# A change to a kernel

A Trainium2 kernel in raw Bass. Each change is traced through the code before it is run; then its result is given, and at the end why.

## The inputs

The reference program's inputs, by name, type and shape:

~~~text
L0_attn_x: float32 [8, 512, 256]
L0_attn_in_proj_w: float32 [256, 1024]
L0_attn_conv_w: float32 [512, 1, 4]
L0_attn_conv_b: float32 [512]
L0_attn_x_proj_w: float32 [512, 160]
L0_attn_dt_proj_w: float32 [128, 512]
L0_attn_dt_proj_b: float32 [512]
L0_attn_out_proj_w: float32 [512, 256]
L0_attn_A_log: float32 [512, 16]
L0_attn_D_param: float32 [512]
L0_ffn_ln1_w: float32 [256]
L0_ffn_ln2_w: float32 [256]
L0_ffn_Wq: float32 [256, 256]
L0_ffn_Wk: float32 [256, 256]
L0_ffn_Wv: float32 [256, 256]
L0_ffn_Wo: float32 [256, 256]
L0_ffn_A: float32 [256, 16]
L0_ffn_B: float32 [16, 1024]
L0_ffn_W_in_base: float32 [1024, 256]
L0_ffn_W_up_base: float32 [1024, 256]
L0_ffn_W_down: float32 [256, 1024]
L1_attn_Wq: float32 [256, 128]
L1_attn_Wk: float32 [256, 128]
L1_attn_Wv: float32 [256, 256]
L1_attn_Wgk1: float32 [256, 16]
L1_attn_Wgk2: float32 [16, 128]
L1_attn_bgk2: float32 [128]
L1_attn_Wg: float32 [256, 256]
L1_attn_g_norm_weight: float32 [64]
L1_attn_Wo: float32 [256, 256]
L1_ffn_router_w: float32 [32, 256]
L1_ffn_gate_w: float32 [32, 96, 256]
L1_ffn_up_w: float32 [32, 96, 256]
L1_ffn_down_w: float32 [32, 256, 96]
~~~

## The kernel

This version passes the check below. Parts that the changes do not touch are left out, as marked.

~~~python
from contextlib import ExitStack
import numpy as np
import concourse.bass as bass
from concourse import mybir
F32 = mybir.dt.float32
BF16 = mybir.dt.bfloat16
ALU = mybir.AluOpType
ACT = mybir.ActivationFunctionType
AX = mybir.AxisListType
P = 128
BATCH, SEQ, HID = 8, 512, 256
NT = SEQ // P
NF = HID // P
INTER, NSTATE, DTRANK, KCONV = 512, 16, 128, 4
NCT = INTER // P
NSSM = DTRANK + 2 * NSTATE
HEADS, HD, RANK, FFN = 16, 16, 16, 1024
# ... lines 18 to 23 left out
NFT = FFN // P
NMT = EXPERTS * EI // P
# ... lines 26 to 31 stand in the diff
    ("ln1", NF), ("ln2", NF),
    ("wq", NF * NQT * P), ("wk", NF * NQT * P), ("wv", NF * HID), ("mod_a", NF * RANK),
# ... lines 34 to 56 left out
class Ring:
    def __init__(self, sem, name, banks, jobs):
        self.banks, self.jobs = banks, jobs
        self.index = {key: j for j, (key, _) in enumerate(jobs)}
        self.ready = Signal(sem(name + "_ready"), len(jobs))
        self.freed = {}
        for e in ("act", "dve"):
            n = sum(1 for _, c in jobs if c == e)
# ... lines 65 to 67 left out
        for _, e in jobs:
# ... lines 69 to 90 left out
def rest_jobs():
# ... lines 92 to 101 left out
    for f in range(NFT):
# ... lines 103 to 107 left out
    jobs += [("dS", c, "dve") for c in range(NCHUNK - 1)] + [("AT", t, "dve") for t in range(NT)]
# ... lines 109 to 111 left out
    for f in range(NFT, NWT):
        jobs += [("gate", f, "act"), ("up", f, "dve"), ("share", f, "dve")]
    return [((name, i), e) for name, i, e in jobs]
def scan_jobs():
    jobs = [("T", c, "act") for c in range(NF)] + [("hid", c, "act") for c in range(NCT)]
    jobs += [("gate", c, "act") for c in range(NCT)] + [("ssm", i, "act") for i in range(2)]
# ... lines 118 to 120 left out
def build(nc, counted, x, w, wt, mod_b, wo, g_gk2, g_norm, out):
    with ExitStack() as ctx:
# ... lines 123 to 181 left out
        bcT = sb("bcT", SEQ, parts=2 * NSTATE)
        xn = drive_all[:, 0:NT * HID].rearrange("p (t d) -> p t d", t=NT)
        ssm = decay_all[:, 0:NT * NSSM].rearrange("p (t n) -> p t n", t=NT)
# ... lines 185 to 198 left out
        NSLOT = 3
        wslot = sb("wslot", NSLOT * WT)[:, :].rearrange("p (s n) -> p s n", s=NSLOT)
        R = sb("rest", 20 * SEQ)
# ... lines 202 to 255 left out
        bc_in = [Signal(sem(f"bc_in{i}"), 16 * NSTATE // 4) for i in range(2)]
        pair_used = Signal(sem("pair_used"), NSTATE // 2, primed=True)
        NU = NSTATE // 2 * NCT
# ... lines 259 to 262 left out
        w_in = [Signal(sem(f"w_in{i}"), 16 * len(range(i, NWT, NSLOT))) for i in range(NSLOT)]
# ... lines 264 to 268 left out
        sv = Steps(sem("scan_dve_steps"), "scan_v", counted)
        sp_ = Steps(sem("scan_pool_steps"), "scan_p", counted)
        sa = Steps(sem("scan_act_steps"), "scan_a", counted)
        rv = Steps(sem("rest_dve_steps"), "rest_v", counted)
        rp = Steps(sem("rest_pool_steps"), "rest_p", counted)
        ra = Steps(sem("rest_act_steps"), "rest_a", counted)
        mark = {}
        bc_dram = nc.dram_tensor("bc_dram", [2 * NSTATE, SEQ], F32).ap()
# ... lines 277 to 284 left out
        def _(sp):
            sp.sem_inc(out_stored.sem, out_stored.per)
            sp.dma_start(res[:, :], w).then_inc(weights_in, 16)
            sp.dma_start(modb[:, :], mod_b).then_inc(weights_in, 16)
            sp.dma_start(gk2[:, :], g_gk2).then_inc(weights_in, 16)
            sp.dma_start(gnorm[:, :], g_norm.partition_broadcast(P)).then_inc(weights_in, 16)
# ... lines 291 to 314 stand in the diff
            g = nc.gpsimd
            k = [0]
# ... lines 317 to 346 left out
            def power(steps, turn, out_, in_, scale, eps, n):
                s = steps.step(g.tensor_scalar(out_, in_, scale, eps, ALU.mult, ALU.add).then_inc(steps.sem, 1))
# ... lines 349 to 354 stand in the diff
                pool.wait_ge(sv.sem, sv.named(turn, "a_ss"))
                apart(pool)
                s = sp_.step(g.tensor_scalar(a_ss[:, 0:NT], a_ss[:, 0:NT], 1.0 / DTRANK, 1e-6, ALU.mult, ALU.add).then_inc(sp_.sem, 1))
# ... lines 358 to 364 stand in the diff
                    s1 = sp_.step(g.tensor_scalar(dt[:, c], sp_exp[:, c], 1.0, -1.0, ALU.add, ALU.add).then_inc(sp_.sem, 1))
                    pool.wait_ge(sa.sem, sa.named(turn, f"sp_log{c}"))
                    pool.wait_ge(sp_.sem, sp_.at(turn, s1))
                    s = sp_.step(g.tensor_tensor(dt[:, c], sp_log[:, c], dt[:, c], ALU.subtract).then_inc(sp_.sem, 1))
                    pool.wait_ge(sp_.sem, sp_.at(turn, s))
# ... lines 370 to 380 stand in the diff
                        g.tensor_tensor(yacc[:, c], drive[:, slot, 0], drive[:, slot, 1], ALU.add).then_inc(unit_added.sem, 1)
                    else:
# ... lines 383 to 390 stand in the diff
                marked("rs0", s)
                pool.wait_ge(rp.sem, rp.at(turn, s))
                s = rp.step(g.tensor_tensor(rs2[:, :], rs[:, :], rs[:, :], ALU.mult).then_inc(rp.sem, 1))
                pool.wait_ge(rp.sem, rp.at(turn, s))
                s = rp.step(g.tensor_tensor(rs2[:, :], rs2[:, :], mv[:, :, 1], ALU.mult).then_inc(rp.sem, 1))
# ... lines 396 to 409 stand in the diff
                pool.wait_ge(ra.sem, ra.named(turn, "g_log"))
                pool.wait_ge(rp.sem, rp.at(turn, s))
                s = rp.step(g.tensor_tensor(cs, g_log, cs, ALU.subtract).then_inc(rp.sem, 1))
                pool.wait_ge(rp.sem, rp.at(turn, s))
# ... lines 414 to 420 stand in the diff
                    rows = slice(h * GK, (h + 1) * GK)
                    s = rp.step(g.tensor_copy(qbd[rows, :, h, :], gq[rows, :].rearrange("p (c i) -> p c i", c=NCHUNK)).then_inc(rp.sem, 1))
                    pool.wait_ge(rp.sem, rp.at(turn, s))
                    apart(pool)
                marked("qbd", s)
                pool.wait_ge(B.freed_sem(("gg", 1)), B.freed_at(turn, ("gg", 1)))
# ... lines 427 to 446 stand in the diff
            act.sem_inc(A.freed["act"].sem, A.freed["act"].per)
            act.sem_inc(B.freed["act"].sem, B.freed["act"].per)
# ... lines 449 to 454 left out
            def empty(ring, turn, key, dst, func=ACT.Copy, src=None, **kw):
                act.wait_ge(ring.ready.sem, ring.filled_at(turn, key))
# ... lines 457 to 475 stand in the diff
                    src = b[:, :].rearrange("p (t n) -> p t n", t=2)[:, :, 0:NSSM]
# ... lines 477 to 498 stand in the diff
                    for n in range(2):
# ... lines 500 to 507 stand in the diff
                    a.activation(xT[:, c], b[:, :], ACT.Identity, scale=ln1[:, c:c + 1])
# ... lines 509 to 515 stand in the diff
                        width = (i // HEADS + 1) * P
                        if i >= NPS:
# ... lines 518 to 521 left out
                    if i >= 2 and i % 2 == 0:
                        j = i - 2
                        width = (j // HEADS + 1) * P
# ... lines 525 to 542 stand in the diff
                empty(B, turn, ("low", 0), lowT[0:RANK, :], src=lambda b: b[0:RANK, :])
                act.wait_ge(B.ready.sem, B.filled_at(turn, ("gk", 0)))
                b = B.bank(("gk", 0))
                s = ra.step(a.activation(g_abs, b[:, :], ACT.Abs, bias=g_bias).then_inc(ra.sem, 1))
                a.activation(g_relu, b[:, :], ACT.Relu, bias=g_nbias[:, :], scale=-1.0).then_inc(B.freed_sem(("gk", 0)), 1)
                act.wait_ge(ra.sem, ra.at(turn, s))
                s = marked("g_exp", ra.step(a.activation(g_abs, g_abs, ACT.Exp, scale=-1.0).then_inc(ra.sem, 1)))
                empty(B, turn, ("gq", 0), gq)
                empty(B, turn, ("gkey", 0), gkey)
                act.wait_ge(ra.sem, ra.at(turn, s))
                marked("g_log", ra.step(a.activation(g_log, g_abs, ACT.Ln, bias=1.0).then_inc(ra.sem, 1)))
# ... lines 554 to 598 stand in the diff
            for signal in (A.freed["dve"], B.freed["dve"], d_free, xa_free, pair_used, inner_ready):
                dve.sem_inc(signal.sem, signal.per)
# ... lines 601 to 614 left out
            def normalise(steps, turn, dst, src, mv_, r, s):
                dve.wait_ge(steps.sem, steps.at(turn, s))
                for t in range(NT):
# ... lines 618 to 630 stand in the diff
                    for k in range(1, KCONV):
# ... lines 632 to 638 stand in the diff
                marked("a_ss", s)
                dve.wait_ge(sp_.sem, sp_.named(turn, "a_rr"))
                dve.wait_ge(A.freed_sem(("ssm", 1)), A.freed_at(turn, ("ssm", 1)))
                s = sv.step(d.tensor_tensor(ssm[:, :, 0:DTRANK], ssm[:, :, 0:DTRANK], bc2(a_ss[:, 0:NT], DTRANK), ALU.mult).then_inc(sv.sem, 1))
# ... lines 643 to 656 stand in the diff
                    if unit >= 2:
                        dve.wait_ge(unit_added.sem, unit_added.at(turn, unit - 1))
# ... lines 659 to 688 stand in the diff
                    s = rv.step(d.tensor_tensor(xb[:, t], xb[:, t], D[i][:, :].rearrange("p (t n) -> p t n", t=2), ALU.add).then_inc(rv.sem, 1))
                dve.wait_ge(rv.sem, rv.at(turn, s))
# ... lines 691 to 696 stand in the diff
                s = normalise(rv, turn, nrm, xa, mv, rs, s)
                dve.wait_ge(rv.sem, rv.at(turn, s))
# ... lines 699 to 701 left out
                dve.sem_inc(xa_free.sem, 1)
                dve.wait_ge(rp.sem, rp.named(turn, "rs2"))
# ... lines 704 to 710 stand in the diff
                    d.tensor_copy(kT[:, i], b[:, :]).then_inc(B.freed_sem(("k", i)), 1)
                for i in range(2):
# ... lines 713 to 719 stand in the diff
                    dve.wait_ge(pv_done.sem, pv_done.at(turn, (t + 1) * HEADS))
                    s = rv.step(d.reciprocal(prob_sum[:, h], prob_sum[:, h]).then_inc(rv.sem, 1))
# ... lines 722 to 726 left out
                for i in range(n + 2):
# ... lines 728 to 733 left out
                    if i >= 2 and i % 2 == 1:
# ... lines 735 to 738 left out
                        dve.wait_ge(B.ready.sem, B.filled_at(turn, ("PT", j)))
                        b = B.bank(("PT", j))
# ... lines 741 to 756 stand in the diff
                    dve.wait_ge(B.freed_sem(("gate", f)), B.freed_at(turn, ("gate", f)))
                    dve.wait_ge(down_done.sem, down_done.at(turn, f - 1))
                    s = rv.step(d.tensor_tensor(inner[:, f % 2], act_gate[:, f % 2], b[:, :], ALU.mult).then_inc(rv.sem, 1))
# ... lines 760 to 772 stand in the diff
                dve.wait_ge(rv.sem, rv.at(turn, s))
                last = cs[:, CHUNK - 1:SEQ:CHUNK]
# ... lines 775 to 780 left out
                dve.wait_ge(ra.sem, ra.named(turn, "e_kg"))
# ... lines 782 to 784 left out
                s = rv.step(d.tensor_tensor(kg, gkey, e_kg, ALU.mult).then_inc(rv.sem, 1))
                dve.wait_ge(ra.sem, ra.named(turn, "g_dec"))
# ... lines 787 to 793 stand in the diff
                    ins = d.tensor_tensor(state[:, c + 1], b[:, 0:GHV], blockdiag[:, :], ALU.mult)
                    ins.then_inc(B.freed_sem(("dS", c)), 1)
# ... lines 796 to 799 left out
                marked("states", s)
                for t in range(NT):
# ... lines 802 to 808 stand in the diff
                marked("g_ss", s)
                dve.wait_ge(rp.sem, rp.named(turn, "g_rr"))
                for t in range(NT):
                    dve.wait_ge(B.freed_sem(("GO", t)), B.freed_at(turn, ("GO", t)))
                    s = rv.step(d.tensor_tensor(go[:, t].rearrange("p (h n) -> p h n", h=GH), go[:, t].rearrange("p (h n) -> p h n", h=GH), bc2(g_ss[:, t * GH:(t + 1) * GH], GV), ALU.mult).then_inc(rv.sem, 1))
# ... lines 814 to 820 stand in the diff
                    t = slice(2 * i, 2 * i + 2)
                    d.tensor_tensor(xb[:, t], xb[:, t], b[:, :].rearrange("p (t n) -> p t n", t=2), ALU.add).then_inc(B.freed_sem(("gout", i)), 1)
                dve.wait_ge(B.freed_sem(("gout", 1)), B.freed_at(turn, ("gout", 1)))
# ... lines 824 to 830 stand in the diff
                top, need, total, v4 = (small[:, i * NT:(i + 1) * NT] for i in (0, 1, 2, 3))
# ... lines 832 to 838 left out
                dve.wait_ge(ra.sem, ra.named(turn, "rt_e"))
# ... lines 840 to 870 left out
                s = rv.step(d.tensor_copy(share_mid, shareT).then_inc(rv.sem, 1))
# ... lines 872 to 878 stand in the diff
                    dve.wait_ge(B.freed_sem(("gate", f)), B.freed_at(turn, ("gate", f)))
# ... lines 880 to 885 left out
                    s = rv.step(d.tensor_tensor(inner[:, f % 2], act_gate[:, f % 2], b[:, :], ALU.mult).then_inc(rv.sem, 1))
# ... lines 887 to 901 stand in the diff
            pe.sem_inc(down_done.sem, down_done.per)
# ... lines 903 to 929 left out
            def token_product(ring, turn, name, src, weights, width, parts):
                for i in range(2):
                    pe.wait_ge(ring.last_sem((name, i)), ring.last_at(turn, (name, i)))
                    b = ring.bank((name, i))
                    for j in range(2):
                        t = 2 * i + j
                        for c in range(parts):
                            m = t_.matmul(b[:, j * 256:j * 256 + width], src[:, c, t * P:(t + 1) * P], weights[:, c],
# ... lines 938 to 963 stand in the diff
                pe.wait_ge(inner_ready.sem, inner_ready.at(turn, f + 1))
                slot = wslot[:, f % NSLOT]
# ... lines 966 to 969 left out
            def mlp_tile(turn, f, src, extra):
                pe.wait_ge(w_in[f % NSLOT].sem, w_in[f % NSLOT].at(turn, 16 * (f // NSLOT + 1)))
                slot = wslot[:, f % NSLOT]
# ... lines 973 to 975 left out
            def rest_part(turn):
# ... lines 977 to 980 left out
                    product(B, turn, ("q", i), [(wq[:, c, i * P:(i + 1) * P], xT[:, c]) for c in range(NF)])
# ... lines 982 to 988 stand in the diff
                for i in range(n + 3):
# ... lines 990 to 1001 left out
                    if i >= 3:
# ... lines 1003 to 1007 left out
                        for k in range(t + 1):
# ... lines 1009 to 1028 stand in the diff
                product(B, turn, ("low", 0), [(g_gk1[:, c], xT[:, c]) for c in range(NF)], rows=RANK)
                pe.wait_ge(B.freed_sem(("low", 0)), B.freed_at(turn, ("low", 0)))
                product(B, turn, ("gk", 0), [(gk2[:, :], lowT[0:RANK, :])])
                product(B, turn, ("gq", 0), [(g_q[:, c], xT[:, c]) for c in range(NF)])
# ... lines 1033 to 1039 stand in the diff
                for c in range(NCHUNK - 1):
                    half = slice((c % 2) * CHUNK, (c % 2 + 1) * CHUNK)
                    product(B, turn, ("dS", c), [(kd_tok[half, c // 2], gv[half, c // 2])], cols=slice(0, GHV))
                pe.wait_ge(rp.sem, rp.named(turn, "qbd"))
                for t in range(NT):
                    pe.wait_ge(B.last_sem(("AT", t)), B.last_at(turn, ("AT", t)))
                    b = B.bank(("AT", t))
                    for j in range(2):
                        c = 2 * t + j
# ... lines 1049 to 1055 stand in the diff
                    pe.wait_ge(B.last_sem(("GO", t)), B.last_at(turn, ("GO", t)))
                    b = B.bank(("GO", t))
                    apart(pe)
                    for j in range(2):
                        c, half = 2 * t + j, slice(j * CHUNK, (j + 1) * CHUNK)
                        if c:
                            t_.matmul(b[half, 0:GHV], gq[:, c * CHUNK:(c + 1) * CHUNK], state[:, c], start=True, stop=False)
                        for h in range(GH):
# ... lines 1064 to 1075 stand in the diff
                pe.wait_ge(B.last_sem(("rt", 0)), B.last_at(turn, ("rt", 0)))
                b = B.bank(("rt", 0))
                for t in range(NT):
                    for c in range(NF):
# ... lines 1080 to 1086 stand in the diff
                for f in range(NFT, NWT + 1):
                    if f < NWT:
                        mlp_tile(turn, f, xT, [])
                        m = f - NFT
# ... lines 1091 to 1102 stand in the diff
def kernel(**inputs):
    import concourse.bacc as _bacc
# ... lines 1105 to 1123 left out
    w = np.concatenate([packed[n] for n, _ in RESIDENT], axis=1)
# ... lines 1125 to 1137 left out
    for _ in range(2):
        nc = _bacc.Bacc("TRN2", target_bir_lowering=False, num_devices=1)
        args = {k: nc.dram_tensor(k, v.shape, mybir.dt.from_np(v.dtype), kind="ExternalInput").ap() for k, v in arrays.items()}
        args["out"] = nc.dram_tensor("out", (BATCH, SEQ, HID), F32, kind="ExternalOutput").ap()
# ... lines 1142 to 1144 left out
~~~

## The check

Each version is built for the chip and then run in the instruction-level simulator with its race detector on. The run must end, and the outputs must be finite and agree with the reference within bounds. A version can fail by a data race, a semaphore race, a deadlock, NaN or inf, wrong values, a read of memory that it has not written, or a refusal by the build. The simulator fills memory that was never written with NaN and refuses most reads of bytes that still belong to an earlier tile. The race detector takes semaphore waits and drains, with what follows from them, as order. Queue order serves between TensorE's matmuls and transposes, except in the row-tile case below; on another engine it does not order a compute instruction's write after an earlier compute instruction's read, whatever the distance. It also counts as data races, when nothing orders them, two engines on one PSUM bank and 32-partition quadrant, reads included; two matmuls from different row tiles of one tiling mode into one bank and quadrant; and two Pool instructions in which different Q7 cores both read or both write the same 16 partitions, the cores being counted from each operand's start partition. A wait on an engine's compute instruction covers its earlier compute instructions. Most reads of SBUF or PSUM bytes last written under another tensor's name are refused, padding included.

## Change 1, to the kernel above

~~~diff
--- before.py
+++ after.py
@@ -26,6 +26,21 @@
 NWT = NFT + NMT
 WT = 2 * NF * P + HID
 MASKED = -3.0e38
+ATT, MLP, MLP_END, GLA, MOE, TURN_END = 22, 152, 202, 204, 240, 372
+AT = {"ln": 3, "in": 8, "conv": 14, "u": 36, "ssm": 42, "dtn": 54, "dt": 68, "units": 100, "out": 336, "end": 346}
+def att(i):
+    return ATT + 1.9 * (i + 1)
+def mlp(f):
+    return MLP + 6 * (f + 1) if f < NFT else MOE + 5.4 * (f - NFT + 1)
+def unit_at(unit):
+    return AT["units"] + (AT["out"] - 6 - AT["units"]) * unit / (NSTATE // 2 * NCT)
+def weave(rest, scan):
+    start = next(scan)
+    for position in rest:
+        while start is not None and start <= position:
+            start = next(scan, None)
+    while start is not None:
+        start = next(scan, None)
 RESIDENT = [
     ("m_in", NF * 2 * INTER), ("m_x", NCT * NSSM), ("m_dt", INTER), ("m_out", NCT * HID),
     ("conv_w", NCT * KCONV), ("conv_b", NCT), ("dt_b", NCT), ("a_log", NCT * NSTATE), ("skip", NCT),
@@ -291,24 +306,32 @@
             sp.dma_start(area(0, SEQ).rearrange("p (c n) -> p c n", c=NF),
                          wo.rearrange("(c p) n -> p c n", p=P)).then_inc(weights_in, 16)
             def scan_in(turn):
+                yield 0
                 sp.wait_ge(xa_free.sem, xa_free.at(turn, 0))
                 sp.dma_start(xa, x[bass.ds(turn, 1)].rearrange("b (t p) d -> p (b t) d", p=P)).then_inc(x_in.sem, 16)
+                yield AT["dtn"] + 3
                 sp.wait_ge(A.freed_sem(("bcT", 0)), A.freed_at(turn, ("bcT", 0)))
                 sp.dma_start(bc_dram, bcT[:, :]).then_inc(bc_out.sem, 16)
                 sp.wait_ge(bc_out.sem, bc_out.at(turn, 16))
                 for pair in range(NSTATE // 2):
+                    yield unit_at(NCT * (pair - 1)) + 4 if pair > 1 else AT["dtn"] + 3
                     sp.wait_ge(pair_used.sem, pair_used.at(turn, pair - 1))
                     rows = bc_dram.rearrange("(g n) t -> g n t", g=2)[:, 2 * pair:2 * pair + 2, :]
                     sp.dma_start(bc[:, pair % 2], rows.partition_broadcast(P)).then_inc(bc_in[pair % 2].sem, 16)
             def rest_io(turn):
                 for f in range(NWT):
+                    yield mlp(f - NSLOT) if f >= NFT + NSLOT or NSLOT <= f < NFT else MLP_END if f >= NFT else 1
                     sp.wait_ge(down_done.sem, down_done.at(turn, f - NSLOT + 1 if f >= NSLOT else max(g for g in range(NWT) if g % NSLOT == f) + 1 - NWT))
                     sp.dma_start(wslot[:, f % NSLOT, :], wt[f]).then_inc(w_in[f % NSLOT].sem, 16)
+                yield TURN_END - 5
                 sp.wait_ge(rv.sem, rv.named(turn, "x_out"))
                 sp.dma_start(out[bass.ds(turn, 1)].rearrange("b (t p) d -> p (b t) d", p=P), xb).then_inc(out_stored.sem, 16)
-            with sp.Fori(0, BATCH) as turn:
-                scan_in(turn)
-                rest_io(turn)
+            for _ in scan_in(0):
+                pass
+            with sp.Fori(0, BATCH - 1) as turn:
+                weave(rest_io(turn), scan_in(turn + 1))
+            for _ in rest_io(BATCH - 1):
+                pass
             sp.wait_ge(out_stored.sem, out_stored.at(BATCH - 1, 16))
         @block.gpsimd
         def _(pool):
@@ -349,6 +372,8 @@
                 pool.wait_ge(steps.sem, steps.at(turn, s))
                 return steps.step(g.tensor_tensor(out_, out_, minus_half[:, 0:n], ALU.pow).then_inc(steps.sem, 1))
             def scan_part(turn):
+                sp_.n = 0
+                yield AT["ln"]
                 pool.wait_ge(sv.sem, sv.named(turn, "a_mv"))
                 apart(pool)
                 marked("a_rs", power(sp_, turn, a_rs[:, :], a_mv[:, :, 1], 1.0, 1e-5, NT))
@@ -358,7 +383,7 @@
                 s = sp_.step(g.tensor_scalar(a_ss[:, NT:3 * NT], a_ss[:, NT:3 * NT], 1.0 / NSTATE, 1e-6, ALU.mult, ALU.add).then_inc(sp_.sem, 1))
                 pool.wait_ge(sp_.sem, sp_.at(turn, s))
                 marked("a_rr", sp_.step(g.tensor_tensor(a_ss[:, :], a_ss[:, :], minus_half[:, 0:3 * NT], ALU.pow).then_inc(sp_.sem, 1)))
-                yield
+                yield AT["dt"]
                 for c in range(NCT):
                     pool.wait_ge(sa.sem, sa.named(turn, f"sp_exp{c}"))
                     apart(pool)
@@ -370,11 +395,12 @@
                     s = sp_.step(g.tensor_tensor(dt[:, c], dt[:, c], sp_exp[:, c], ALU.add).then_inc(sp_.sem, 1))
                     pool.wait_ge(sp_.sem, sp_.at(turn, s))
                     marked(f"dt{c}", sp_.step(g.tensor_tensor(dt[:, c], dt[:, c], sp_relu[:, c], ALU.add).then_inc(sp_.sem, 1)))
-                    yield
+                    yield AT["dt"] + (c + 1) * 5
                 pool.wait_ge(sp_.sem, sp_.at(turn, s + 1))
                 apart(pool)
                 marked("decay_zero", sp_.step(g.memset(decay_all[:, 0:4 * SEQ:SEQ], 0.0).then_inc(sp_.sem, 1)))
                 for unit in range(NU):
+                    yield unit_at(unit) + 4
                     c, slot = unit % NCT, unit % 2
                     pool.wait_ge(unit_done.sem, unit_done.at(turn, unit + 1))
                     if unit < NCT:
@@ -383,8 +409,8 @@
                         s = sp_.step(g.tensor_tensor(drive[:, slot, 0], drive[:, slot, 0], drive[:, slot, 1], ALU.add).then_inc(sp_.sem, 1))
                         pool.wait_ge(sp_.sem, sp_.at(turn, s))
                         g.tensor_tensor(yacc[:, c], yacc[:, c], drive[:, slot, 0], ALU.add).then_inc(unit_added.sem, 1)
-                    yield
             def rest_part(turn):
+                rp.n = 0
                 pool.wait_ge(rv.sem, rv.named(turn, "mv0"))
                 apart(pool)
                 s = power(rp, turn, rs[:, :], mv[:, :, 1], 1.0, 1e-5, NT)
@@ -396,14 +422,14 @@
                 pool.wait_ge(rp.sem, rp.at(turn, s))
                 apart(pool)
                 marked("rs2", power(rp, turn, rs2[:, :], rs2[:, :], 1.0, 1e-6, NT))
-                yield
+                yield MLP_END - 2
                 pool.wait_ge(rv.sem, rv.named(turn, "mv1"))
                 apart(pool)
                 marked("rs1", power(rp, turn, rs[:, :], mv[:, :, 1], 1.0, 1e-5, NT))
                 pool.wait_ge(rv.sem, rv.named(turn, "att_done"))
                 apart(pool)
                 marked("qbd0", rp.step(g.memset(R[:, 11 * SEQ:15 * SEQ], 0.0).then_inc(rp.sem, 1)))
-                yield
+                yield GLA + 5
                 pool.wait_ge(ra.sem, ra.named(turn, "g_exp"))
                 apart(pool)
                 s = rp.step(g.tensor_scalar(cs, g_abs, 1.0, -1.0, ALU.add, ALU.add).then_inc(rp.sem, 1))
@@ -414,7 +440,7 @@
                 s = rp.step(g.tensor_tensor(cs, cs, g_abs, ALU.add).then_inc(rp.sem, 1))
                 pool.wait_ge(rp.sem, rp.at(turn, s))
                 marked("g_soft", rp.step(g.tensor_tensor(g_log, cs, g_relu, ALU.add).then_inc(rp.sem, 1)))
-                yield
+                yield GLA + 9
                 pool.wait_ge(rv.sem, rv.named(turn, "qg"))
                 apart(pool)
                 for h in range(GH):
@@ -427,20 +453,21 @@
                 for t in range(NT):
                     s = rp.step(g.tensor_tensor(gg[:, t].rearrange("p (h n) -> p h n", h=GH), gg[:, t].rearrange("p (h n) -> p h n", h=GH), gnorm[:, :].unsqueeze(1).broadcast_to([P, GH, GV]), ALU.mult).then_inc(rp.sem, 1))
                 marked("gg", s)
-                yield
+                yield GLA + 22
                 pool.wait_ge(rv.sem, rv.named(turn, "g_ss"))
                 apart(pool)
                 marked("g_rr", power(rp, turn, g_ss[:, :], g_ss[:, :], 1.0 / GV, 1e-5, NT * GH))
-                yield
+                yield MOE - 6
                 pool.wait_ge(rv.sem, rv.named(turn, "mv2"))
                 apart(pool)
                 marked("rsm", power(rp, turn, rs[:, :], mv[:, :, 1], 1.0, 1e-5, NT))
-                yield
-            with pool.Fori(0, BATCH) as turn:
-                for _ in scan_part(turn):
-                    pass
-                for _ in rest_part(turn):
-                    pass
+                yield TURN_END
+            for _ in scan_part(0):
+                pass
+            with pool.Fori(0, BATCH - 1) as turn:
+                weave(rest_part(turn), scan_part(turn + 1))
+            for _ in rest_part(BATCH - 1):
+                pass
         @block.scalar
         def _(act):
             a = nc.scalar
@@ -457,19 +484,21 @@
                 b = ring.bank(key)
                 a.activation(dst, b[:, :] if src is None else src(b), func, **kw).then_inc(ring.freed_sem(key), 1)
             def scan_part(turn):
+                sa.n = 0
+                yield AT["in"] + 1
                 for c in range(NF):
                     empty(A, turn, ("T", c), xnT[:, c])
                 for c in range(NCT):
                     empty(A, turn, ("hid", c), hid[:, c, KCONV - 1:])
-                    yield
+                    yield AT["in"] + 2 * c + 2
                 for c in range(NCT):
                     empty(A, turn, ("gate", c), sgate[:, c], ACT.Silu)
-                yield
+                yield AT["u"]
                 for c in range(NCT):
                     act.wait_ge(sv.sem, sv.named(turn, f"conv{c}"))
                     s = sa.step(a.activation(u[:, c], dt[:, c], ACT.Silu, bias=conv_b[:, c:c + 1]).then_inc(sa.sem, 1))
                 marked("u", s)
-                yield
+                yield AT["ssm"] + 1
                 for i in range(2):
                     act.wait_ge(A.ready.sem, A.filled_at(turn, ("ssm", i)))
                     b = A.bank(("ssm", i))
@@ -477,22 +506,25 @@
                     s = sa.step(a.activation(ssm_sq[:, 2 * i:2 * i + 2], src, ACT.Square).then_inc(sa.sem, 1))
                     a.activation(ssm[:, 2 * i:2 * i + 2], src, ACT.Copy).then_inc(A.freed_sem(("ssm", i)), 1)
                 marked("ssm_sq", s)
-                yield
+                yield AT["dtn"] + 1
                 empty(A, turn, ("dtT", 0), dtnT[:, :])
                 empty(A, turn, ("bcT", 0), bcT[:, :], src=lambda b: b[0:2 * NSTATE, :])
                 for c in range(NCT):
+                    if c % 2 == 0:
+                        yield AT["dtn"] + 5 + 2 * c
                     act.wait_ge(A.ready.sem, A.filled_at(turn, ("dtp", c)))
                     b = A.bank(("dtp", c))
                     s = sa.step(a.activation(sp_exp[:, c], b[:, :], ACT.Abs, bias=dt_b[:, c:c + 1]).then_inc(sa.sem, 1))
                     a.activation(sp_relu[:, c], b[:, :], ACT.Relu, bias=dt_b[:, c:c + 1]).then_inc(A.freed_sem(("dtp", c)), 1)
                     act.wait_ge(sa.sem, sa.at(turn, s))
                     marked(f"sp_exp{c}", sa.step(a.activation(sp_exp[:, c], sp_exp[:, c], ACT.Exp, scale=-1.0).then_inc(sa.sem, 1)))
+                yield AT["dtn"] + 12
                 for c in range(NCT):
                     act.wait_ge(sa.sem, sa.at(turn, mark[f"sp_exp{c}"]))
                     marked(f"sp_log{c}", sa.step(a.activation(sp_log[:, c], sp_exp[:, c], ACT.Ln, bias=1.0).then_inc(sa.sem, 1)))
-                yield
                 act.wait_ge(sp_.sem, sp_.named(turn, "decay_zero"))
                 for unit in range(NU):
+                    yield unit_at(unit) - 3
                     pair, c, slot = unit // NCT, unit % NCT, unit % 2
                     if unit >= 2:
                         act.wait_ge(decay_used.sem, decay_used.at(turn, unit - 1))
@@ -500,8 +532,8 @@
                         i = a.activation(decay[:, slot, n, 1:], dt[:, c, 1:], ACT.Exp,
                                          scale=a_neg[:, c, 2 * pair + n:2 * pair + n + 1])
                     i.then_inc(decay_ready.sem, 1)
-                    yield
             def rest_part(turn):
+                ra.n = 0
                 for c in range(NF):
                     act.wait_ge(B.ready.sem, B.filled_at(turn, ("zT", c)))
                     b = B.bank(("zT", c))
@@ -509,7 +541,7 @@
                     a.activation(hT[:, c], b[:, :], ACT.Identity, scale=ln2[:, c:c + 1]).then_inc(B.freed_sem(("zT", c)), 1)
                 for i in range(NQT):
                     empty(B, turn, ("q", i), qT[:, i], scale=HD ** -0.5)
-                yield
+                yield ATT
                 n = NT * HEADS
                 for i in range(n + 2):
                     if i < n:
@@ -525,18 +557,18 @@
                         if j >= NPS:
                             act.wait_ge(pv_done.sem, pv_done.at(turn, j - NPS + 1))
                         empty(B, turn, ("PT", j), probT[:, j % NPS, 0:width], src=lambda b: b[:, 0:width])
-                    yield
+                    yield att(i)
                 for c in range(NF):
                     empty(B, turn, ("oT", c), oT[:, c])
                 empty(B, turn, ("mod", 0), tanhT, ACT.Tanh, src=lambda b: b[0:RANK, :])
-                yield
+                yield MLP
                 for f in range(NFT):
                     act.wait_ge(inner_ready.sem, inner_ready.at(turn, f - 1))
                     act.wait_ge(B.ready.sem, B.filled_at(turn, ("gate", f)))
                     b = B.bank(("gate", f))
                     i = a.activation(act_gate[:, f % 2], b[:, :], ACT.Silu)
                     i.then_inc(B.freed_sem(("gate", f)), 1)
-                    yield
+                    yield mlp(f)
                 for c in range(NF):
                     empty(B, turn, ("nT", c), xT[:, c])
                 act.wait_ge(rv.sem, rv.named(turn, "mv1"))
@@ -554,45 +586,46 @@
                 for i in range(2):
                     empty(B, turn, ("gg", i), gg[:, 2 * i:2 * i + 2], ACT.Silu,
                           src=lambda b: b[:, :].rearrange("p (t n) -> p t n", t=2))
-                yield
+                yield GLA + 6
                 act.wait_ge(rv.sem, rv.named(turn, "cs"))
                 ra.step(a.activation(e_q, cs, ACT.Exp, scale=-1.0 / 16).then_inc(ra.sem, 1))
                 marked("e_kg", ra.step(a.activation(e_kg, cs, ACT.Exp, scale=1.0 / 16).then_inc(ra.sem, 1)))
                 act.wait_ge(rv.sem, rv.named(turn, "cs_rel"))
                 ra.step(a.activation(e_kd, e_kd, ACT.Exp, scale=1.0 / 16).then_inc(ra.sem, 1))
                 marked("g_dec", ra.step(a.activation(g_last[:, :], cs[:, CHUNK - 1:SEQ:CHUNK], ACT.Exp, scale=-1.0 / 16).then_inc(ra.sem, 1)))
-                yield
+                yield GLA + 10
                 empty(B, turn, ("kdT", 0), kd_tok, src=lambda b: b[:, :].rearrange("p (t n) -> p t n", t=NT))
-                yield
+                yield GLA + 12
                 for t in range(NT):
                     act.wait_ge(B.ready.sem, B.filled_at(turn, ("GO", t)))
                     b = B.bank(("GO", t))
                     s = ra.step(a.activation(go_sq[:, t], b[:, 0:GHV], ACT.Square).then_inc(ra.sem, 1))
                     a.activation(go[:, t], b[:, 0:GHV], ACT.Copy).then_inc(B.freed_sem(("GO", t)), 1)
                     marked(f"go_sq{t}", s)
-                    yield
+                    yield GLA + 14 + 3 * t
                 for c in range(NF):
                     empty(B, turn, ("goT", c), goT[:, c])
-                yield
+                yield GLA + 30
                 for c in range(NF):
                     empty(B, turn, ("mT", c), xT[:, c])
-                yield
+                yield MOE - 4
                 act.wait_ge(rv.sem, rv.named(turn, "rt_lm"))
                 marked("rt_e", ra.step(a.activation(rt["e"], rt["lm"], ACT.Exp).then_inc(ra.sem, 1)))
                 empty(B, turn, ("wT", 0), shareT, src=lambda b: b[0:EXPERTS, :])
-                yield
+                yield MOE
                 for f in range(NFT, NWT):
                     act.wait_ge(inner_ready.sem, inner_ready.at(turn, f - 1))
                     act.wait_ge(B.ready.sem, B.filled_at(turn, ("gate", f)))
                     b = B.bank(("gate", f))
                     i = a.activation(act_gate[:, f % 2], b[:, :], ACT.Silu)
                     i.then_inc(B.freed_sem(("gate", f)), 1)
-                    yield
-            with act.Fori(0, BATCH) as turn:
-                for _ in scan_part(turn):
-                    pass
-                for _ in rest_part(turn):
-                    pass
+                    yield mlp(f)
+            for _ in scan_part(0):
+                pass
+            with act.Fori(0, BATCH - 1) as turn:
+                weave(rest_part(turn), scan_part(turn + 1))
+            for _ in rest_part(BATCH - 1):
+                pass
         @block.vector
         def _(dve):
             d = nc.vector
@@ -618,13 +651,15 @@
                     s = steps.step(d.tensor_scalar(dst[:, t], src[:, t], mv_[:, t, 0:1], r[:, t:t + 1], ALU.subtract, ALU.mult).then_inc(steps.sem, 1))
                 return s
             def scan_part(turn):
+                sv.n = 0
+                yield AT["ln"]
                 dve.wait_ge(x_in.sem, x_in.at(turn, 16))
                 s = norm_stats(sv, turn, xa, a_stats, a_mv, "a_mv")
                 dve.wait_ge(sp_.sem, sp_.named(turn, "a_rs"))
                 marked("xn", normalise(sv, turn, xn, xa, a_mv, a_rs, s))
                 z = sv.step(d.memset(hid[:, :, 0:KCONV - 1], 0.0).then_inc(sv.sem, 1))
                 dve.wait_ge(sv.sem, sv.at(turn, z))
-                yield
+                yield AT["conv"]
                 for c in range(NCT):
                     dve.wait_ge(A.freed_sem(("hid", c)), A.freed_at(turn, ("hid", c)))
                     s = sv.step(d.tensor_scalar(dt[:, c], hid[:, c, 0:SEQ], conv_w[:, c, 0:1], None, ALU.mult).then_inc(sv.sem, 1))
@@ -632,7 +667,7 @@
                         dve.wait_ge(sv.sem, sv.at(turn, s))
                         s = sv.step(d.scalar_tensor_tensor(dt[:, c], hid[:, c, k:k + SEQ], conv_w[:, c, k:k + 1], dt[:, c], ALU.mult, ALU.add).then_inc(sv.sem, 1))
                     marked(f"conv{c}", s)
-                    yield
+                    yield AT["conv"] + 4 * (c + 1) if c < NCT - 1 else AT["ssm"] + 2
                 dve.wait_ge(sa.sem, sa.named(turn, "ssm_sq"))
                 sv.step(d.tensor_reduce(a_ss[:, 0:NT], ssm_sq[:, :, 0:DTRANK], AX.X, ALU.add).then_inc(sv.sem, 1))
                 s = sv.step(d.tensor_reduce(a_ss[:, NT:3 * NT].rearrange("p (t g) -> p t g", t=NT), ssm_sq[:, :, DTRANK:].rearrange("p t (g n) -> p t g n", g=2), AX.X, ALU.add).then_inc(sv.sem, 1))
@@ -643,14 +678,15 @@
                 for g in range(2):
                     s = sv.step(d.tensor_tensor(ssm[:, :, DTRANK + g * NSTATE:DTRANK + (g + 1) * NSTATE], ssm[:, :, DTRANK + g * NSTATE:DTRANK + (g + 1) * NSTATE], bc2(a_ss[:, NT + g:3 * NT:2], NSTATE), ALU.mult).then_inc(sv.sem, 1))
                 marked("ssm_n", s)
-                yield
+                yield AT["dt"] + 24
                 for c in range(NCT):
                     dve.wait_ge(sp_.sem, sp_.named(turn, f"dt{c}"))
                     s = sv.step(d.tensor_tensor(dtu[:, c], dt[:, c], u[:, c], ALU.mult).then_inc(sv.sem, 1))
                 dve.wait_ge(sv.sem, sv.at(turn, s))
                 dve.wait_ge(sp_.sem, sp_.named(turn, "decay_zero"))
-                yield
+                yield unit_at(0)
                 for unit in range(NU):
+                    yield unit_at(unit)
                     pair, c, slot = unit // NCT, unit % NCT, unit % 2
                     if c == 0:
                         dve.wait_ge(bc_in[pair % 2].sem, bc_in[pair % 2].at(turn, 16 * (pair // 2 + 1)))
@@ -659,30 +695,32 @@
                     s = sv.step(d.tensor_tensor(drive[:, slot], dtu[:, c].unsqueeze(1).broadcast_to([P, 2, SEQ]), bc[:, pair % 2, 0], ALU.mult).then_inc(sv.sem, 1))
                     dve.wait_ge(sv.sem, sv.at(turn, s))
                     dve.wait_ge(decay_ready.sem, decay_ready.at(turn, unit + 1))
+                    yield unit_at(unit) + 2
                     flat = drive[:, slot].rearrange("p n t -> p (n t)")
                     d.tensor_tensor_scan(flat, decay[:, slot].rearrange("p n t -> p (n t)"), flat, 0.0,
                                          ALU.mult, ALU.add).then_inc(decay_used.sem, 1)
                     dve.wait_ge(decay_used.sem, decay_used.at(turn, unit + 1))
+                    yield unit_at(unit) + 4
                     i = d.tensor_tensor(drive[:, slot], drive[:, slot], bc[:, pair % 2, 1], ALU.mult)
                     i.then_inc(unit_done.sem, 1)
                     if c == NCT - 1:
                         dve.wait_ge(unit_done.sem, unit_done.at(turn, unit + 1))
                         dve.sem_inc(pair_used.sem, 1)
-                    yield
+                yield AT["out"]
                 for c in range(NCT):
                     dve.wait_ge(unit_added.sem, unit_added.at(turn, NU - NCT + c + 1))
                     s = sv.step(d.scalar_tensor_tensor(yacc[:, c], u[:, c], skip[:, c:c + 1], yacc[:, c], ALU.mult, ALU.add).then_inc(sv.sem, 1))
                     dve.wait_ge(sv.sem, sv.at(turn, s))
                     s = sv.step(d.tensor_tensor(yacc[:, c], yacc[:, c], sgate[:, c], ALU.mult).then_inc(sv.sem, 1))
                     marked(f"y{c}", s)
-                yield
+                yield AT["out"] + 2
                 for i in range(2):
                     dve.wait_ge(A.ready.sem, A.filled_at(turn, ("out", i)))
                     b = A.bank(("out", i))
                     t = slice(2 * i, 2 * i + 2)
                     ins = d.tensor_tensor(xa[:, t], xa[:, t], b[:, :].rearrange("p (t n) -> p t n", t=2), ALU.add)
                     ins.then_inc(A.freed_sem(("out", i)), 1)
-                yield
+                yield AT["end"]
             def add_down(turn, use):
                 for i in range(2):
                     t = slice(2 * i, 2 * i + 2)
@@ -691,6 +729,7 @@
                 dve.sem_inc(d_free.sem, 1)
                 return s
             def rest_part(turn):
+                rv.n = 0
                 dve.wait_ge(A.freed_sem(("out", 1)), A.freed_at(turn, ("out", 1)))
                 s = norm_stats(rv, turn, xa, stats, mv, "mv0")
                 dve.wait_ge(rp.sem, rp.named(turn, "rs0"))
@@ -704,7 +743,7 @@
                 for t in range(NT):
                     s = rv.step(d.tensor_scalar(nrm[:, t], nrm[:, t], rs2[:, t:t + 1], None, ALU.mult).then_inc(rv.sem, 1))
                 marked("zn", s)
-                yield
+                yield 2
                 for i in range(NQT):
                     dve.wait_ge(B.ready.sem, B.filled_at(turn, ("k", i)))
                     b = B.bank(("k", i))
@@ -713,7 +752,7 @@
                     dve.wait_ge(B.ready.sem, B.filled_at(turn, ("v", i)))
                     b = B.bank(("v", i))
                     d.tensor_copy(v[:, 2 * i:2 * i + 2], b[:, :].rearrange("p (t n) -> p t n", t=2)).then_inc(B.freed_sem(("v", i)), 1)
-                yield
+                yield ATT
                 n = NT * HEADS
                 def query_tile(t):
                     h = slice(t * HEADS, (t + 1) * HEADS)
@@ -741,16 +780,16 @@
                         d.tensor_copy(probT[:, j % NPS, 0:width], b[:, 0:width]).then_inc(B.freed_sem(("PT", j)), 1)
                     if i >= HEADS + 4 and (i - 4) % HEADS == 0:
                         query_tile((i - 4) // HEADS - 1)
-                    yield
+                    yield att(i)
                 s = query_tile(NT - 1)
                 marked("att_done", s)
-                yield
+                yield MLP - 3
                 dve.wait_ge(B.ready.sem, B.filled_at(turn, ("hA", 0)))
                 b = B.bank(("hA", 0))
                 dve.wait_ge(B.freed_sem(("mod", 0)), B.freed_at(turn, ("mod", 0)))
                 ins = d.scalar_tensor_tensor(gmod, tanhT, 0.1, b[0:RANK, :], ALU.mult, ALU.mult)
                 ins.then_inc(B.freed_sem(("hA", 0)), 1)
-                yield
+                yield MLP
                 for f in range(NFT):
                     dve.wait_ge(B.ready.sem, B.filled_at(turn, ("up", f)))
                     b = B.bank(("up", f))
@@ -760,13 +799,13 @@
                     dve.wait_ge(rv.sem, rv.at(turn, s))
                     dve.sem_inc(B.freed["dve"].sem, 1)
                     dve.sem_inc(inner_ready.sem, 1)
-                    yield
+                    yield mlp(f)
                 dve.wait_ge(down_done.sem, down_done.at(turn, NFT))
                 s = add_down(turn, 0)
                 s = norm_stats(rv, turn, xb, stats, mv, "mv1")
                 dve.wait_ge(rp.sem, rp.named(turn, "rs1"))
                 marked("gn", normalise(rv, turn, nrm, xb, mv, rs, s))
-                yield
+                yield GLA
                 dve.wait_ge(rp.sem, rp.named(turn, "g_soft"))
                 s = rv.step(d.tensor_tensor_scan(cs, chunk_starts[:, :], g_log, 0.0, ALU.mult, ALU.add).then_inc(rv.sem, 1))
                 marked("cs", s)
@@ -787,7 +826,7 @@
                 s = rv.step(d.tensor_tensor(e_kd, gkey, e_kd, ALU.mult).then_inc(rv.sem, 1))
                 marked("kd", s)
                 dve.wait_ge(rv.sem, rv.at(turn, s))
-                yield
+                yield GLA + 10
                 for c in range(NCHUNK - 1):
                     dve.wait_ge(B.ready.sem, B.filled_at(turn, ("dS", c)))
                     b = B.bank(("dS", c))
@@ -802,7 +841,7 @@
                     dve.wait_ge(B.ready.sem, B.filled_at(turn, ("AT", t)))
                     b = B.bank(("AT", t))
                     d.tensor_tensor(at_m[:, t], b[:, 0:GH * CHUNK], tri[:, :], ALU.mult).then_inc(B.freed_sem(("AT", t)), 1)
-                yield
+                yield GLA + 16
                 for t in range(NT):
                     dve.wait_ge(ra.sem, ra.named(turn, f"go_sq{t}"))
                     s = rv.step(d.tensor_reduce(g_ss[:, t * GH:(t + 1) * GH], go_sq[:, t].rearrange("p (h n) -> p h n", h=GH), AX.X, ALU.add).then_inc(rv.sem, 1))
@@ -814,7 +853,7 @@
                 dve.wait_ge(rv.sem, rv.at(turn, s))
                 s = rv.step(d.tensor_tensor(go, go, gg, ALU.mult).then_inc(rv.sem, 1))
                 marked("go", s)
-                yield
+                yield GLA + 28
                 for i in range(2):
                     dve.wait_ge(B.ready.sem, B.filled_at(turn, ("gout", i)))
                     b = B.bank(("gout", i))
@@ -824,7 +863,7 @@
                 s = norm_stats(rv, turn, xb, stats, mv, "mv2")
                 dve.wait_ge(rp.sem, rp.named(turn, "rsm"))
                 marked("mn", normalise(rv, turn, nrm, xb, mv, rs, s))
-                yield
+                yield GLA + 31
                 dve.wait_ge(B.ready.sem, B.filled_at(turn, ("rt", 0)))
                 b = B.bank(("rt", 0))
                 by = lambda ap: ap.rearrange("p (t e) -> p t e", t=NT)
@@ -872,7 +911,7 @@
                 dve.wait_ge(rv.sem, rv.at(turn, s))
                 s = rv.step(d.tensor_tensor(share[2 * EXPERTS:], shareT, share_mid, ALU.subtract).then_inc(rv.sem, 1))
                 marked("share3", s)
-                yield
+                yield MOE
                 for f in range(NFT, NWT):
                     dve.wait_ge(B.ready.sem, B.filled_at(turn, ("up", f)))
                     b = B.bank(("up", f))
@@ -887,15 +926,16 @@
                     dve.wait_ge(rv.sem, rv.at(turn, s))
                     dve.sem_inc(B.freed["dve"].sem, 1)
                     dve.sem_inc(inner_ready.sem, 1)
-                    yield
+                    yield mlp(f)
                 dve.wait_ge(down_done.sem, down_done.at(turn, NWT))
                 marked("x_out", add_down(turn, 1))
-                yield
-            with dve.Fori(0, BATCH) as turn:
-                for _ in scan_part(turn):
-                    pass
-                for _ in rest_part(turn):
-                    pass
+                yield TURN_END
+            for _ in scan_part(0):
+                pass
+            with dve.Fori(0, BATCH - 1) as turn:
+                weave(rest_part(turn), scan_part(turn + 1))
+            for _ in rest_part(BATCH - 1):
+                pass
         @block.tensor
         def _(pe):
             t_ = nc.tensor
@@ -938,26 +978,30 @@
                                           start=(c == 0), stop=(c == parts - 1))
                     filled(ring, m)
             def scan_part(turn):
+                yield AT["in"]
                 pe.wait_ge(sv.sem, sv.named(turn, "xn"))
                 to_features(A, turn, "T", xn)
                 pe.wait_ge(A.freed_sem(("T", 1)), A.freed_at(turn, ("T", 1)))
                 for n in range(2 * NCT):
                     product(A, turn, (("hid", "gate")[n // NCT], n % NCT),
                             [(m_in[:, c, n * P:(n + 1) * P], xnT[:, c]) for c in range(NF)])
-                    yield
+                    yield AT["in"] + 2 * (n + 1) if n < 2 * NCT - 1 else AT["ssm"]
                 pe.wait_ge(sa.sem, sa.named(turn, "u"))
                 token_product(A, turn, "ssm", u, m_x, NSSM, NCT)
-                yield
+                yield AT["dtn"]
                 pe.wait_ge(sv.sem, sv.named(turn, "ssm_n"))
                 transposes(A, turn, ("dtT", 0), [(slice(t * P, (t + 1) * P), ssm[:, t, 0:DTRANK]) for t in range(NT)])
                 transposes(A, turn, ("bcT", 0), [(slice(t * P, (t + 1) * P), ssm[:, t, DTRANK:]) for t in range(NT)])
+                yield AT["dtn"] + 4
                 pe.wait_ge(A.freed_sem(("dtT", 0)), A.freed_at(turn, ("dtT", 0)))
                 for c in range(NCT):
+                    if c == 2:
+                        yield AT["dtn"] + 8
                     product(A, turn, ("dtp", c), [(m_dt[:, c * P:(c + 1) * P], dtnT[:, :])])
-                yield
+                yield AT["out"]
                 pe.wait_ge(sv.sem, sv.named(turn, f"y{NCT - 1}"))
                 token_product(A, turn, "out", yacc, m_out, HID, NCT)
-                yield
+                yield AT["end"]
             def down(turn, f, use, first, last):
                 if first:
                     pe.wait_ge(d_free.sem, d_free.at(turn, use))
@@ -982,7 +1026,7 @@
                 for i in range(NQT):
                     product(B, turn, ("k", i), [(wk[:, c, i * P:(i + 1) * P], xT[:, c]) for c in range(NF)])
                 token_product(B, turn, "v", xT, wv, HID, NF)
-                yield
+                yield ATT
                 pe.wait_ge(B.freed_sem(("q", NQT - 1)), B.freed_at(turn, ("q", NQT - 1)))
                 pe.wait_ge(B.freed_sem(("v", 1)), B.freed_at(turn, ("v", 1)))
                 n = NT * HEADS
@@ -1009,20 +1053,20 @@
                             m = t_.matmul(D[t % 2][:, h * HD:(h + 1) * HD], probT[:, j % NPS, k * P:(k + 1) * P],
                                           v[:, k, h * HD:(h + 1) * HD], start=(k == 0), stop=(k == t))
                         m.then_inc(pv_done.sem, 1)
-                    yield
+                    yield att(i)
                 pe.wait_ge(rv.sem, rv.named(turn, "att_done"))
                 to_features(B, turn, "oT", o_tok)
                 pe.wait_ge(B.freed_sem(("oT", 1)), B.freed_at(turn, ("oT", 1)))
                 product(B, turn, ("mod", 0), [(wo_a[:, c], oT[:, c]) for c in range(NF)], rows=RANK)
                 product(B, turn, ("hA", 0), [(mod_a[:, c], hT[:, c]) for c in range(NF)], rows=RANK)
-                yield
+                yield MLP
                 pe.wait_ge(B.freed_sem(("hA", 0)), B.freed_at(turn, ("hA", 0)))
                 for f in range(NFT + 1):
                     if f < NFT:
                         mlp_tile(turn, f, hT, [(modb[:, f * P:(f + 1) * P], gmod)])
                     if f:
                         down(turn, f - 1, NT, f == 1, f == NFT)
-                    yield
+                    yield mlp(f)
                 pe.wait_ge(rv.sem, rv.named(turn, "gn"))
                 to_features(B, turn, "nT", nrm)
                 pe.wait_ge(B.freed_sem(("nT", 1)), B.freed_at(turn, ("nT", 1)))
@@ -1033,7 +1077,7 @@
                 product(B, turn, ("gkey", 0), [(g_k[:, c], xT[:, c]) for c in range(NF)])
                 token_product(B, turn, "gv", xT, g_v, GHV, NF)
                 token_product(B, turn, "gg", xT, g_g, GHV, NF)
-                yield
+                yield GLA + 4
                 pe.wait_ge(rv.sem, rv.named(turn, "kd"))
                 transposes(B, turn, ("kdT", 0), [(slice(t * P, (t + 1) * P), e_kd[:, t * P:(t + 1) * P]) for t in range(NT)])
                 pe.wait_ge(B.freed_sem(("kdT", 0)), B.freed_at(turn, ("kdT", 0)))
@@ -1049,7 +1093,7 @@
                         m = t_.matmul(b[j * CHUNK:(j + 1) * CHUNK, 0:GH * CHUNK], kg[:, c * CHUNK:(c + 1) * CHUNK],
                                       qbd[:, c].rearrange("p h i -> p (h i)"), start=True, stop=True)
                     filled(B, m)
-                yield
+                yield GLA + 13
                 pe.wait_ge(rv.sem, rv.named(turn, "states"))
                 for t in range(NT):
                     pe.wait_ge(B.freed_sem(("AT", t)), B.freed_at(turn, ("AT", t)))
@@ -1064,12 +1108,12 @@
                             m = t_.matmul(b[half, h * GV:(h + 1) * GV], at_m[half, t, h * CHUNK:(h + 1) * CHUNK],
                                           gv[half, t, h * GV:(h + 1) * GV], start=(c == 0), stop=(c == 0 or h == GH - 1))
                     filled(B, m)
-                    yield
+                    yield GLA + 14 + 3 * t
                 pe.wait_ge(rv.sem, rv.named(turn, "go"))
                 to_features(B, turn, "goT", go)
                 pe.wait_ge(B.freed_sem(("goT", 1)), B.freed_at(turn, ("goT", 1)))
                 token_product(B, turn, "gout", goT, g_o, HID, NF)
-                yield
+                yield GLA + 30
                 pe.wait_ge(rv.sem, rv.named(turn, "mn"))
                 to_features(B, turn, "mT", nrm)
                 pe.wait_ge(B.freed_sem(("mT", 1)), B.freed_at(turn, ("mT", 1)))
@@ -1080,7 +1124,7 @@
                         m = t_.matmul(b[:, t * EXPERTS:(t + 1) * EXPERTS], xT[:, c, t * P:(t + 1) * P], router[:, c],
                                       start=(c == 0), stop=(c == NF - 1))
                 filled(B, m)
-                yield
+                yield MOE - 3
                 pe.wait_ge(rv.sem, rv.named(turn, "share"))
                 transposes(B, turn, ("wT", 0), [(slice(t * P, (t + 1) * P), rt["sel"][:, t * EXPERTS:(t + 1) * EXPERTS]) for t in range(NT)])
                 pe.wait_ge(rv.sem, rv.named(turn, "share3"))
@@ -1091,12 +1135,13 @@
                         product(B, turn, ("share", f), [(select[:, m * P:(m + 1) * P], share)])
                     if f > NFT:
                         down(turn, f - 1, NT + 1, f == NFT + 1, f == NWT)
-                    yield
-            with pe.Fori(0, BATCH) as turn:
-                for _ in scan_part(turn):
-                    pass
-                for _ in rest_part(turn):
-                    pass
+                    yield mlp(f)
+            for _ in scan_part(0):
+                pass
+            with pe.Fori(0, BATCH - 1) as turn:
+                weave(rest_part(turn), scan_part(turn + 1))
+            for _ in rest_part(BATCH - 1):
+                pass
         for s in (sv, sp_, sa, rv, rp, ra):
             mark[s.name] = s.n
     return mark
~~~

### Trace

1. Hunks, in diff order.
 - Constants, `att`, `mlp`, `unit_at` and `weave` are added: positions for the issue order only.
 - SP: `scan_in` and `rest_io` become generators. `scan_in(0)` goes ahead of the loop, `weave(rest_io(turn), scan_in(turn + 1))` runs for 7 trips, and `rest_io(7)` follows. Touches `xa`, `bc_dram`, `bc`, `wslot`, `out`.
 - Pool: `sp_.n = 0` and `rp.n = 0`, positions at the yields, and the unit yield moved to the head of the unit. Touches `dt`, `yacc`, `drive`, `rs`, `cs`, `qbd`, `gg`.
 - ACT: counter resets and positions. `dtp` is cut in pairs, and each decay unit starts at `unit_at(unit) - 3`.
 - DVE: counter resets. Each unit is cut into three pieces, at `unit_at`, `+ 2` and `+ 4`. The other yields get positions.
 - PE: positions, with extra cuts in the `dtn` part.
 - No buffer, bank, shape or semaphore is added.

2. Does emitting each part twice spoil the step counts? Scan steps are emitted in the prologue and in the loop body, and rest steps in the loop body and in the epilogue. `sv.n = 0`, `sp_.n = 0`, `sa.n = 0`, `rp.n = 0`, `ra.n = 0` and `rv.n = 0` restart each emission. Marks therefore take the same numbers both times, and the final `mark[s.name] = s.n` holds one turn's count. The resets close this, as far as the printed uses of `Steps` show; its body is left out.

3. May x of turn+1 overwrite `xa` while rest(turn) reads it? SP waits `xa_free.at(turn, 0)` with turn+1. DVE issues `dve.sem_inc(xa_free.sem, 1)` in the first rest piece, ahead of the yield at 2. DVE scan starts at 3, after that piece. The wait holds the load back. The waits in the left-out lines around that increment are not visible.

4. Cross-turn reuse inside the scan. `xnT` of turn+1 follows `A.ready` for `T`, which PE fills after the earlier turn's products. `sgate` of turn+1 follows PE's wait on `y3` of the previous turn. `bc` is guarded by `pair_used.at(turn, pair - 1)`. `bcT` follows a DVE chain that waited on `bc_in`, and SP issued those loads after waiting on `bc_out`. Nothing is open in the printed lines. The placement of `sp_exp`, `ssm_sq` and the ring banks is left out.

5. Rule of `weave`: before the rest piece that follows a yield of p, every scan piece with start <= p is issued. Each engine queue is then fixed. A cycle is possible where a rest piece waits on a piece with a later position on another engine. The waits have to be compared with the positions.

6. Start of the loop. PE's first rest piece fills `k` and `v`, whose banks DVE frees in its piece at 2. DVE has no scan piece before 3, so nothing comes between. In attention, piece i starts at 22 + 1.9i on PE, ACT and DVE alike. DVE's `query_tile(0)` at i = 20 needs `pv_done` 16, which PE gives at i = 18. No cycle here.

7. End of the first MLP. `mlp(7)` = 152 + 48 = 200. PE's last MLP piece yields `mlp(8)`, and 8 < NFT is false (NFT = 1024 / 128 = 8), so the value is 240 + 5.4 = 245.4. The `nT` piece of PE is thus placed at 245.4, although ACT waits for it from 200. PE's scan pieces lie at 62 and next at 336, so none slips in ahead. The odd number is harmless.

8. GLA section, DVE against Pool. DVE rest: `yield GLA`, which is 204, then at once `dve.wait_ge(rp.sem, rp.named(turn, "g_soft"))`. Pool rest: `marked("g_soft", ...)` stands after `yield GLA + 5`, which is 209. A DVE piece at 204 waits on a Pool piece at 209. Does a Pool scan piece get in between that needs a later DVE piece?

9. Unit positions: NCT = 512 / 128 = 4 and NSTATE // 2 * NCT = 32, so `unit_at(u)` = 100 + 230u/32 = 100 + 7.1875u.
 - Unit 13: 193.4375; Pool adds it at 197.4375.
 - Unit 14: 200.625; the scan piece at 202.625, the last piece on DVE at 204.625, and Pool's piece also at 204.625.
 - Unit 15: 207.8125; Pool's piece at 211.8125.

10. DVE queue in the first loop trip (rest 0, scan 1): the rest piece after 200 (`add_down`, `mv1`, `gn`); on position 204, the unit 14 pieces starting at 200.625 and 202.625. The pending start is 204.625, and 204.625 <= 204 is false. The rest piece with the wait for `g_soft` is issued next. Only at its following yield, `GLA + 10` = 214, does the piece with `i.then_inc(unit_done.sem, 1)` for unit 14 come.

11. Pool queue in the same trip: the rest piece after 200 (`rs1`, `qbd0`); on position 209, the unit 14 piece, as 204.625 <= 209. It begins with `pool.wait_ge(unit_done.sem, unit_done.at(turn, unit + 1))`, turn 1 and count 15. The `g_soft` piece is issued after it.

12. Can the count be met otherwise? Each unit increments `unit_done` once. The prologue gives 32 and units 0 to 13 of scan(1) give 14, so 46 against the needed 47. The priming list `A.freed, B.freed, d_free, xa_free, pair_used, inner_ready` does not contain `unit_done`, and the other printed primings name other signals. The missing increment stands on DVE behind the wait for `g_soft`. Can `g_soft` come earlier? Its only printed writer is the Pool piece behind the blocked wait. DVE waits for Pool, and Pool waits for DVE. The Trainium skill's architecture page gives each engine its own instruction stream, synchronised only through semaphores, so neither wait can be passed over.

13. Would the old order meet this? There scan(t) ended on both engines before rest(t) began, so the pair of waits could not cross. The crossing comes from 204 < 204.625 <= 209 alone.

14. Remaining places, briefly. ACT decay unit u at `unit_at(u) - 3` needs DVE's unit u-2 piece at `unit_at(u) - 12.375`: earlier. SP's pair 2 at 132.75 needs unit 3, finished at 125.5625: earlier. DVE `out` at 336 needs Pool's unit 31 at 326.8125: earlier.

15. Weighing. Steps 10 to 12 give a closed cycle in the first loop trip, on every schedule, since the queues are fixed by `weave`. A race in left-out placements is possible but unsupported. The forecast is that the run will stop with DVE waiting on `g_soft` and Pool on `unit_done` 47.

Verdict before the run: it deadlocks (chance of passing: 3 in 100).

### Result

The version deadlocked.

~~~text
DeadlockException: Deadlock detected!
simulate(): machine quiescent with 9 timeline(s) still parked — deadlock:
  Core 0: DVE waits for PL, PL waits for DVE.
  The program has branches, so an instruction said to be still to come may never run.
  Core 0: DVE is stuck at I-4306 (TensorScalarPtr, kernel.py:810): rest_pool_steps (Sem133) is 9 and must be >= 13. PL I-585 (TensorScalarPtr, kernel.py:371) adds 1 on each pass of its loop, and PL is stuck in that loop at I-836; 49 more instructions would add to it.
  Core 0: PL is stuck at I-836 (TensorTensor, kernel.py:409): unit_done (Sem119) is 46 and must be >= 47. DVE I-3814 (TensorTensor, kernel.py:704) adds 1 on each pass of its loop, and DVE is stuck in that loop at I-4306; 31 more instructions would add to it.
  Core 0: SP is stuck at I-172 (DMACopy, kernel.py:320): pair_used (Sem116) is 19 and must be >= 20. DVE I-3939 (EventSemaphore, just before kernel.py:771) adds 1 on each pass of its loop, and DVE is stuck in that loop at I-4306; 7 more instructions would add to it.
  Core 0: PE is stuck at I-7604 (RegisterAlu, just before kernel.py:959): rest_dve_steps (Sem132) is 47 and must be >= 52. DVE I-3243 (BNStats, kernel.py:642) adds 1 on each pass of its loop, and DVE is stuck in that loop at I-430
~~~

## Trying a fix

Steps 10 to 12 found it: DVE's `rest_pool_steps` 9 of 13 is `g_soft`; Pool's `unit_done` 46 of 47 is unit 14. The same slip recurs: DVE at 232 waits for `rsm`, Pool at 234 first issues unit 18, finished by DVE only at 233.375.

~~~diff
--- before.py
+++ after.py
@@ -430,5 +430,5 @@
                 apart(pool)
                 marked("qbd0", rp.step(g.memset(R[:, 11 * SEQ:15 * SEQ], 0.0).then_inc(rp.sem, 1)))
-                yield GLA + 5
+                yield GLA
                 pool.wait_ge(ra.sem, ra.named(turn, "g_exp"))
                 apart(pool)
@@ -458,5 +458,5 @@
                 apart(pool)
                 marked("g_rr", power(rp, turn, g_ss[:, :], g_ss[:, :], 1.0 / GV, 1e-5, NT * GH))
-                yield MOE - 6
+                yield GLA + 28
                 pool.wait_ge(rv.sem, rv.named(turn, "mv2"))
                 apart(pool)
~~~

At 204 Pool issues only through unit 13, at 232 only through unit 17; DVE finishes both beforehand, so `g_soft` and `rsm` can arrive. DVE at 220 against Pool's `g_rr` at 226 holds, because unit 17 starts on Pool at 226.1875. Counts and buffers stay. ACT's later positions, 210, 224 and 236, hold no blocking decay unit. A race in left-out placements that the deadlock hid remains possible, but the order looks closed. Chance of passing: 85 in 100.

The patched version passed the check.

The run confirms that the patched version ends and passes; it was not run on a chip. The patch cures the crossing without added waits. It gives up only the issue of unit 14 ahead of `g_soft` and of unit 18 ahead of `rsm` on Pool; the weaving stays. The hunk for `rsm` was not tested alone. `g_rr` still stands at 226 on Pool against 220 on DVE; unit 17 clears it by 0.1875.

## Why change 1 failed

The rule comes from the order of the waits. Before a rest piece, `weave` issues each scan piece with a start up to its position, so a rest piece that another engine waits for must not stand behind a scan piece that waits for an instruction which that engine issues only after its wait. Engines are independent instruction streams ordered by semaphores, so a chip would hang too (not run). Before the change each engine issued the scan of a turn whole, ahead of its rest.

The trace in hindsight. The forecast was right, and by the right cause. Steps 8 to 12 decided it, and they hold.

The trace missed something, though. Step 14 checked only a few other places, not every DVE wait on Pool. The wait for `rsm` has the same crossing by the printed positions. The first deadlock stopped the run before that place, and the patched version moved both pieces at once, so no run showed the second deadlock by itself.

Steps 2, 3 and 4 leaned in part on left-out lines (`Steps`, the lines around the `xa_free` increment, buffer placement). The patched version's clean run supports them for the simulator. Step 15's possible race is not seen there either.

To carry over. When two instruction streams are woven by position on several engines, compare each cross-engine wait's position on both engines with every woven piece between them. The two engines deadlock if a woven piece ahead of the producer waits, directly or through other engines, for an instruction that the consumer's engine issues only behind the consumer. A producer placed later than its consumer leaves room for such a piece, but equal positions do not rule one out.
